# A change to a kernel

A Trainium2 kernel in raw Bass. Each change is traced through the code before it is run; then its result is given, and at the end why.

## The inputs

From the reference program:

~~~python
kernel_name = 'mk_vit_tower_cls_d1_tok_img1024_r4_618f38'
~~~

The reference program's inputs, by name, type and shape:

~~~text
x: float32 [32, 3, 96, 96]
cls_tok: float32 [1, 1, 256]
L0_tok_W: float32 [768, 256]
L0_tok_b: float32 [256]
L0_tok_cls_token: float32 [1, 1, 256]
L0_tok_pos_embedding: float32 [1, 37, 256]
L0_tok_gamma: float32 [256]
L0_tok_beta: float32 [256]
L0_attn_Wq: float32 [256, 512]
L0_attn_bq: float32 [512]
L0_attn_Wk: float32 [256, 512]
L0_attn_bk: float32 [512]
L0_attn_Wv: float32 [256, 512]
L0_attn_bv: float32 [512]
L0_attn_Wo: float32 [512, 256]
L0_attn_bo: float32 [256]
L0_attn_alpha: float32 [8, 64]
L0_attn_aug_param: float32 [1, 8, 64]
L0_attn_ln_scale: float32 [256]
L0_attn_ln_bias: float32 [256]
L0_ffn_wg: float32 [256, 8]
L0_ffn_w1: float32 [8, 256, 512]
L0_ffn_w3: float32 [8, 256, 512]
L0_ffn_w2: float32 [8, 512, 256]
~~~

## The kernel

This version passes the check below. Parts that the changes do not touch are left out, as marked.

~~~python
from contextlib import ExitStack
import concourse.bass as bass
from concourse import mybir
F32 = mybir.dt.float32
F16 = mybir.dt.float16
I32 = mybir.dt.int32
ALU = mybir.AluOpType
ACT = mybir.ActivationFunctionType
AX = mybir.AxisListType.X
P = 128
B = 32
C, SIDE, PATCH = 3, 96, 16
NPATCH = (SIDE // PATCH) ** 2
T = B * NPATCH
NSP = 2
S = NPATCH + NSP
E = 256
EK = E // P
D = C * PATCH * PATCH
DK = D // P
HEADS, HDIM = 8, 64
INNER = HEADS * HDIM
MK = INNER // P
NEXP = 8
HID = 512
HK = HID // P
CAP = 1024
TILES = T // P
SLOTS = TILES + 1
NCH = 3
TPC = TILES // NCH
CW = TPC * P
TC = NPATCH // NCH
COLS = NSP + T
SEG = TC + 1
BANK = 512
SX, SW, SY, SO, SXS, ST_ = 64.0, 256.0, 256.0, 64.0, 1024.0, 16.0
SA = 4096.0
SR = 128.0
TIE_BIG = 2048.0
BITS = 3
ROUNDS = 30 // BITS
NCAND = 2 ** BITS - 1
RAW = 3
K_ONES, K_W32, K_EARLIER, K_SAME, K_LOWER, K_SPEC = (i * P for i in range(6))
K_TRI = 6 * P
K_COEF = K_TRI + B
K_SPSEL = K_COEF + 2 * B
K_ID16 = K_SPSEL + 2
K_SPREAD = K_ID16 + P
K16 = K_SPREAD + INNER
R_BIAS, R_CLS, R_POS0 = NPATCH, NPATCH + 1, NPATCH + 2
RROWS = NPATCH + 3
K_IDENT = 0
K_BLK = K_IDENT + P
K_CHAN = K_BLK + MK * HEADS
K_WG = K_CHAN + 5 * MK
K32 = K_WG + EK * NEXP
V_GAMMA, V_BETA, V_BO, V_LNS, V_LNB = (i * E for i in range(5))
def slots_of(c):
    return list(range(0 if c == 0 else 1 + TPC * c, 1 + TPC * (c + 1)))
def col0(c):
    return 0 if c == 0 else NSP + CW * c
def width(c):
    return CW + (NSP if c == 0 else 0)
def slot_cols(s, c):
    if s == 0:
        return 0, NSP
    return (NSP if c == 0 else 0) + (s - 1 - TPC * c) * P, P
def vit_tower(nc, xT, cls_tok, tok_w, added, selectors, vectors, small, wqkv, wo, w13, w2, k16_in, cand_in,
              out_patch, out_spec):
    with ExitStack() as ctx:
        def sb(name, shape, dt=F32):
            return ctx.enter_context(nc.sbuf_tensor(name, shape, dt))
        def sem(name):
            return ctx.enter_context(nc.semaphore(name))
        bank = [ctx.enter_context(nc.psum_tensor(f"bank{i}", [P, BANK], F32)) for i in range(8)]
        raw_rows = nc.dram_tensor("raw_rows", (NEXP, T), F32, kind="Internal").ap()
        raw_rows_sp = nc.dram_tensor("raw_rows_sp", (NEXP, NSP), F32, kind="Internal").ap()
        score_rows = nc.dram_tensor("score_rows", (NEXP, T), F32, kind="Internal").ap()
        k16 = sb("k16", [P, K16], F16)
        k32 = sb("k32", [P, K32])
        cand = sb("cand", [P, ROUNDS, NCAND], I32)
        ident = k32[:, K_IDENT:K_IDENT + P]
        blk = k32[:, K_BLK:K_BLK + MK * HEADS].rearrange("p (m h) -> p m h", m=MK)
        bq, bk, bv, alpha, aug = (k32[:, K_CHAN + i * MK:K_CHAN + (i + 1) * MK] for i in range(5))
        wg = k32[:, K_WG:K_WG + EK * NEXP].rearrange("p (k e) -> p k e", k=EK)
        vec = sb("vec", [P, 5 * E])
        gam, bet, bob, lns, lnb = (vec[:, v:v + E] for v in (V_GAMMA, V_BETA, V_BO, V_LNS, V_LNB))
        bk_s, v_scale, v_bias, decay, aug_h, ez = (sb(n, [P, MK]) for n in
                                                   ("bk_s", "v_scale", "v_bias", "decay", "aug_h", "ez"))
        half32 = sb("half32", [P, 1])
        minus_half = sb("minus_half", [P, 4])
        eps_of = [sb("eps_tok", [P, 4]), sb("eps6", [P, 4]), sb("eps5", [P, 4])]
        zero16 = sb("zero16", [P, P], F16)
        cls_sb = sb("cls_sb", [1, E])
        add_rows = sb("add_rows", [RROWS, E])
        add_hi, add_lo = sb("add_hi", [RROWS, E], F16), sb("add_lo", [RROWS, E], F16)
        WMAX = CW + NSP
        wst = sb("wst", [P, 2, 3 * EK * HID])
        wh = sb("wh", [P, 2, 3 * EK * HID], F16)
        wl = sb("wl", [P, 2, 3 * EK * HID], F16)
        staged = wst[:].rearrange("p a n -> p (a n)")
        n_tw, n_qw, n_ow = DK * E, 3 * EK * INNER, MK * E
        tw = staged[:, 0:n_tw]
        qw = staged[:, n_tw:n_tw + n_qw]
        ow = staged[:, n_tw + n_qw:n_tw + n_qw + n_ow]
        def region(name, words):
            t, place = sb(name, [P, words]), [0]
            def at(shape, dt=F32, start=None):
                if start is not None:
                    place[0] = start
                n = 1
                for x in shape:
                    n *= x
                w = n if dt != F16 else (n + 1) // 2
                v = t[:, place[0]:place[0] + w]
                place[0] += w
                assert place[0] <= words, (name, place[0])
                if dt == F16:
                    v = v.bitcast(F16)
                if len(shape) == 1:
                    return v
                names = [f"a{i}" for i in range(len(shape))]
                return v.rearrange(f"p ({' '.join(names)}) -> p {' '.join(names)}",
                                   **{a: x for a, x in zip(names[1:], shape[1:])})
            return at
        at = region("front_weights", n_tw + n_qw + n_ow)
        twh, twl = at([n_tw], F16), at([n_tw], F16)
        qwh, qwl = at([n_qw], F16), at([n_qw], F16)
        owh, owl = at([n_ow], F16), at([n_ow], F16)
        Hh, Hl = at([2, HK, WMAX], F16, start=0), at([2, HK, WMAX], F16)
        rows = at([2, P])
        tri_e, sp_e = at([B, 2, NEXP], F16), at([B, 2, NEXP], F16)
        rank_sp = at([B, 2, NEXP])
        msp = at([B, 2, NEXP])
        ysp = at([EK, NEXP, NSP])
        def w13_of(w, par, which, k, m):
            o = (which * EK + k) * HID + m * P
            return w[:, par, o:o + P]
        def w2_of(w, par, m):
            o = 2 * EK * HID + m * E
            return w[:, par, o:o + E]
        def qkv_of(w, which, k, m):
            o = (which * EK + k) * INNER + m * P
            return w[:, o:o + P]
        H = sb("H", [P, SLOTS, E])
        Y = sb("Y", [P, SLOTS, E])
        y2T = sb("y2T", [P, EK, COLS])
        at = region("front", 16200)
        px = at([NCH, DK, CW])
        pxh, pxl = at([NCH, DK, CW], F16), at([NCH, DK, CW], F16)
        yTh, yTl = at([EK, WMAX], F16), at([EK, WMAX], F16)
        oTh, oTl = at([MK, WMAX], F16), at([MK, WMAX], F16)
        q0 = at([4, MK, WMAX], start=0)
        U, STt, DEC = (at([MK * B * SEG], start=NCH * DK * CW + i * MK * B * SEG) for i in range(3))
        Us, STs, DECs = (t.rearrange("p (m b t) -> p m b t", m=MK, b=B) for t in (U, STt, DEC))
        sB = at([2, COLS], start=0)
        OUT = at([TILES, E])
        xh1, xl1 = at([EK, COLS], F16), at([EK, COLS], F16)
        at = region("odd_chunk", 4 * MK * WMAX)
        selector = at([SLOTS * P], F16)
        q1 = at([4, MK, WMAX], start=0)
        X32 = at([EK, COLS], start=0)
        xh0, xl0 = at([EK, COLS], F16), at([EK, COLS], F16)
        sg, Tt = at([2, WMAX]), at([2, WMAX])
        prod = at([EK * NSP, B, NEXP], start=0)
        osum, osp = at([EK, NSP, B]), at([EK, NSP, B])
        q_, qk_, vp_, th_ = ([t[:, i] for t in (q0, q1)] for i in range(4))
        xh, xl = [xh0, xh1], [xl0, xl1]
        stats = sb("stats", [P, 4, 6])
        mean = [[sb(f"mean{k}{c}", [P, 4, 2]) for c in range(NCH)] for k in range(4)]
        rstd = [[sb(f"rstd{k}{c}", [P, 4]) for c in range(NCH)] for k in range(4)]
        shift = [[sb(f"shift{k}{c}", [P, 4]) for c in range(NCH)] for k in range(4)]
        var_eps = sb("var_eps", [P, 4])
        mx = sb("mx", [P, 4])
        dd = sb("dd", [P, 4, HEADS])
        ex = sb("ex", [P, 4, HEADS])
        sm = sb("sm", [P, 4])
        attn = sb("attn", [P, 4, HEADS])
        attn_hl = sb("attn_hl", [P, 4, 2, HEADS], F16)
        logits_T = sb("logits_T", [HEADS, WMAX])
        attn_T = sb("attn_T", [2 * HEADS, WMAX], F16)
        us2 = sb("us2", [P, MK, NSP])
        sp_state = sb("sp_state", [P, MK, NSP])
        sp_tmp = sb("sp_tmp", [P, MK])
        SC = sb("SC", [P, SLOTS, NEXP])
        SM = sb("SM", [P, TILES, NEXP])
        lo = sb("lo", [P, NEXP], I32)
        mid = sb("mid", [P, NCAND, NEXP], I32)
        ge = sb("ge", [P, SLOTS, NCAND, NEXP], F16)
        fl = sb("fl", [P, NCAND, NEXP])
        inc = sb("inc", [P, NEXP], I32)
        gt = sb("gt", [P, SLOTS, NEXP], F16)
        eq = sb("eq", [P, SLOTS, NEXP], F16)
        esum = sb("esum", [P, NEXP], F16)
        room = sb("room", [P, NEXP])
        allow = sb("allow", [P, SLOTS, NEXP])
        allow_sp = sb("allow_sp", [P, 2, NEXP], F16)
        asp = sb("asp", [P, 2, NEXP])
        keep = sb("keep", [P, TILES, NEXP])
        keep_s = sb("keep_s", [P, RAW, TILES])
        rows_sp = sb("rows_sp", [NEXP, NSP])
        h2sp = sb("h2sp", [P, EK, NSP])
        px_in = [sem(f"px_in{c}") for c in range(NCH)]
        tokw_in, added_in, selectors_in, cls_in, vec_in, k16_dma, small_in = (sem(n) for n in (
            "tokw_in", "added_in", "selectors_in", "cls_in", "vec_in", "k16_dma", "small_in"))
        qw_in, ow_in = sem("qw_in"), sem("ow_in")
        ew_in = [sem("ew_in0"), sem("ew_in1")]
        sB_in = [sem("sB_in0"), sem("sB_in1")]
        rows_out, out_done = sem("rows_out"), sem("out_done")
        filled, added_hi, added_lo = sem("filled"), sem("added_hi"), sem("added_lo")
        logits_T_mm, logits_T_ready = sem("logits_T_mm"), sem("logits_T_ready")
        tokw_hi, qw_hi, ow_hi = sem("tokw_hi"), sem("qw_hi"), sem("ow_hi")
# ... lines 215 to 217 left out
        tok_mm, tok_read = sem("tok_mm"), sem("tok_read")
        mean_ready, rstd_ready = sem("mean_ready"), sem("rstd_ready")
        h_ready, y_ready, bias_in = sem("h_ready"), sem("y_ready"), sem("bias_in")
        yT_mm, yT_hi, yT_lo = sem("yT_mm"), sem("yT_hi"), sem("yT_lo")
# ... lines 222 to 248 left out
        class Steps:
            def __init__(self, eng, s):
                self.eng, self.s, self.n = eng, s, 0
            def did(self, ins):
                self.n += 1
                ins.then_inc(self.s, 1)
            def wait(self):
                self.eng.wait_ge(self.s, self.n)
            def then(self, ins):
                self.did(ins)
                self.wait()
        ORDER = """A0 W0 B0 W1 T0 W2 Q00 A1 B1 W3 Q01 A2 Q02 Q03 T1 S0 Q10 L0 B2 Q11 R0 Q12 P0 Q13 T2 S1 O0
                   Q20 L1 N0 Q21 R1 Q22 P1 Q23 G0 S2 O1 L2 X0 H00 N1 H01 R2 G1 H02 P2 H03 X1 D0 O2 H10 N2
                   H11 G2 H12 X2 H13""".split()
        WEIGHTS_AT = "Q20 Q21 R1 Q22 Q23 G0".split()
        NORMS = [({"A": 0, "B": 1, "O": 2, "N": 3}[x[0]], int(x[1])) for x in ORDER if x[0] in "ABON"]
        def norm_count(which, c):
            return NORMS.index((which, c)) + 1
        def before(stage, kinds):
            return sum(x[0] in kinds for x in ORDER[:ORDER.index(stage)])
        def slots_until(c):
            return slots_of(c)[-1] + 1
        def units(unit, loop):
            for j in range(2, NCH * RAW + 1):
                unit(j // NCH, j // NCH % 2, j % NCH)
            with loop(0, (NEXP - 1 - RAW) // 2) as pair:
                for i in range(2):
                    e, par = pair * 2 + (RAW + i), (RAW + i) % 2
                    unit(e, par, 1)
                    unit(e, par, 2)
                    unit(e + 1, 1 - par, 0)
            for c in (1, 2):
                unit(NEXP - 1, (NEXP - 1) % 2, c)
        def rounds_at(n):
            return [r for r in (n - 2 * HK,) if 0 <= r < ROUNDS]
        def token_pieces(static, e, i):
            if static and e == NEXP - 1:
                return []
            if static and e == 0:
                return [2 * (i - 9), 2 * (i - 9) + 1] if i >= 9 else []
            return [i - 4] if 4 <= i <= 9 else []
        def hidden_bank(static, e, i, which):
            if static and e == 0 and i < 2 * HK:
                return bank[(2, 6)[which]]
            if static and e < 2:
                return bank[5 + which]
            return bank[5 + (2 * i + which) % 3]
        TOK_PLACE = [(s // 2, s % 2) for s in range(SLOTS)]
        TOK_DONE = [max(s for s in range(SLOTS) if TOK_PLACE[s][0] == b_) + 1 for b_, _ in TOK_PLACE]
        def tok_out(s):
            b_, half = TOK_PLACE[s]
            return bank[b_][:, half * E:(half + 1) * E]
        def sums(i):
            return bank[(i + 1) // 2][:, (i + 1) % 2 * E:][:, 0:E]
# ... lines 303 to 317 left out
            def load_expert(e, par):
                sp.dma_start(wst[:, par, 0:2 * EK * HID], w13[e]).then_inc(ew_in[par], 16)
                sp.dma_start(wst[:, par, 2 * EK * HID:], w2[e]).then_inc(ew_in[par], 16)
# ... lines 321 to 335 left out
                             ).then_inc(sB_in[par], 16)
            def load_weights(e, par):
                sp.wait_ge(ew_lo, (e - 1) * 6)
                sp.dma_start(wst[:, par, 0:2 * EK * HID], w13[e]).then_inc(ew_in[par], 16)
                sp.dma_start(wst[:, par, 2 * EK * HID:], w2[e]).then_inc(ew_in[par], 16)
            load_weights(2, 0)
            load_weights(3, 1)
            sp.wait_ge(rows_ready, 1)
            sp.dma_start(score_rows.rearrange("e (s n) -> s e n", n=P), rows[0:TILES * NEXP, 1, :]
                         ).then_inc(rows_out, 16)
            sp.wait_ge(rows_out, 48)
            def load_scores(e, par):
                sp.wait_ge(xs_ready, (e - 2) * NCH)
                sp.dma_start(sB[:, par, NSP:], score_rows[bass.ds(e, 1), :].to_broadcast([P, T])
                             ).then_inc(sB_in[par], 16)
                sp.dma_start(sB[:, par, 0:NSP], raw_rows_sp[bass.ds(e, 1), :].to_broadcast([P, NSP])
                             ).then_inc(sB_in[par], 16)
            load_scores(3, 1)
            with sp.Fori(2, NEXP // 2) as pair:
                for par in range(2):
                    e = pair * 2 + par
                    load_weights(e, par)
                    load_scores(e, par)
            for i in range(TILES // 3):
                sp.wait_ge(out_ready, 3 * (i + 1))
                sp.dma_start(out_patch[:, 3 * i:3 * i + 3], OUT[:, 3 * i:3 * i + 3]).then_inc(out_done, 16)
            sp.wait_ge(osp_ready, 1)
            sp.dma_start(out_spec, osp).then_inc(out_done, 16)
            sp.wait_ge(out_done, 16 * (1 + TILES // 3))
        def y2T_bank(c, k):
            return bank[7] if c else bank[6 + k]
        @block.gpsimd
        def _(pool):
            G = nc.gpsimd
            steps = Steps(pool, pool_step)
            pool.dma_start(cls_sb[:], cls_tok).then_inc(cls_in, 16)
            G.memset(lo[:], 0).then_inc(filled, 1)
            G.memset(half32[:], SO / 2).then_inc(filled, 1)
            G.memset(zero16[:], 0.0).then_inc(filled, 1)
            G.memset(minus_half[:], -0.5).then_inc(filled, 1)
            G.memset(eps_of[0][:], 1e-5 * (SX * SW) ** 2).then_inc(filled, 1)
            G.memset(eps_of[1][:], 1e-6).then_inc(filled, 1)
            G.memset(eps_of[2][:], 1e-5).then_inc(filled, 1)
            pool.wait_ge(filled, 7)
            pool.wait_ge(vec_in, 16)
            def norm(which, c):
                ns = len(slots_of(c))
                m, r, b = mean[which][c], rstd[which][c], shift[which][c]
                pool.wait_ge(mean_ready, norm_count(which, c))
                steps.then(G.tensor_tensor(var_eps[:, 0:ns], m[:, 0:ns, 1], eps_of[(0, 2, 1, 2)[which]][:, 0:ns], ALU.add))
                steps.then(G.tensor_tensor(r[:, 0:ns], var_eps[:, 0:ns], minus_half[:, 0:ns], ALU.pow))
                if which % 2 == 0:
                    G.tensor_copy(var_eps[:, 0:ns], r[:, 0:ns]).then_inc(rstd_ready, 1)
                else:
                    steps.then(G.tensor_tensor(b[:, 0:ns], m[:, 0:ns, 0], r[:, 0:ns], ALU.mult))
                    G.tensor_scalar(b[:, 0:ns], b[:, 0:ns], -1.0, 0.0, ALU.mult, ALU.add).then_inc(rstd_ready, 1)
            def weights_hi(e, par):
                if isinstance(e, int):
                    pool.wait_ge(ew_in[par], 32 * (e // 2 + 1))
                else:
                    pool.wait_ge(ew_in[par], (e - par) * 16 + 32)
                    pool.sem_inc(pool_step, 1)
                G.tensor_scalar(wh[:, par], wst[:, par], SW, 0.0, ALU.mult, ALU.add).then_inc(ew_hi, 1)
            for stage in ORDER:
                c = int(stage[1])
                if stage[0] == "W":
                    continue
                sl = slots_of(c)
                ns, s0, w = len(sl), sl[0], width(c)
                if stage[0] in "ABON":
                    norm({"A": 0, "B": 1, "O": 2, "N": 3}[stage[0]], c)
                elif stage[0] == "T":
                    pool.wait_ge(y_ready, slots_until(c))
                    G.tensor_tensor(H[:, s0:s0 + ns, :], H[:, s0:s0 + ns, :],
                                    lnb.unsqueeze(1).to_broadcast([P, ns, E]), ALU.add).then_inc(bias_in, 1)
                elif stage[0] == "P":
                    pool.wait_ge(sig_ready, c + 1)
                    for m in range(0, MK, 2 if c == NCH - 1 else 1):
                        pool.wait_ge(qs_ready, MK * c + m + 1)
                        G.tensor_tensor(qk_[c % 2][:, m, 0:w], qk_[c % 2][:, m, 0:w], th_[c % 2][:, m, 0:w],
                                        ALU.add).then_inc(o_ready, 1)
                if stage == "S1":
                    weights_hi(0, 0)
                if stage == "O1":
                    weights_hi(1, 1)
            def scaled_tokens(e, par):
                pool.wait_ge(sB_in[par], (32 * (e // 2) + (32 if par else 0)) if isinstance(e, int)
                             else (e - par) * 16 + (32 if par else 0))
                for c in range(NCH):
                    a, w = col0(c), width(c)
                    for k in range(EK):
                        ins = G.tensor_tensor(X32[:, k, a:a + w], y2T[:, k, a:a + w], sB[:, par, a:a + w],
                                              ALU.mult)
                    ins.then_inc(xs_ready, 1)
            def next_expert(e, par):
                pool.wait_ge(xs_hi, e * (NCH * EK))
                pool.wait_ge(xs_lo, e * (NCH * EK))
                scaled_tokens(e, par)
                pool.wait_ge(dn_mm, (e - 1) * NCH)
                weights_hi(e, par)
            pool.wait_ge(xs_hi, NCH * EK)
            pool.wait_ge(xs_lo, NCH * EK)
            scaled_tokens(1, 1)
            next_expert(2, 0)
            next_expert(3, 1)
            with pool.Fori(2, NEXP // 2) as pair:
                for par in range(2):
                    next_expert(pair * 2 + par, par)
        @block.scalar
        def _(act):
            A = nc.scalar
            act.wait_ge(tokw_in, 16)
            A.activation(twh, tw, ACT.Copy, scale=SW).then_inc(tokw_hi, 1)
            for c in range(NCH):
                act.wait_ge(px_in[c], 16)
                for k in (0, DK // 2):
                    A.activation(pxh[:, c, k:k + DK // 2], px[:, c, k:k + DK // 2], ACT.Copy, scale=SX
                                 ).then_inc(px_hi, 1)
                if c == 0:
                    act.wait_ge(added_in, 16)
                    A.activation(add_hi[:], add_rows[:], ACT.Copy, scale=SR).then_inc(added_hi, 1)
            act.wait_ge(qw_in, 16)
            for i in range(3):
                a = i * EK * INNER
                A.activation(qwh[:, a:a + EK * INNER], qw[:, a:a + EK * INNER], ACT.Copy, scale=SW
                             ).then_inc(qw_hi, 1)
            act.wait_ge(ow_in, 16)
            A.activation(owh, ow, ACT.Copy, scale=SW).then_inc(ow_hi, 1)
            act.wait_ge(small_in, 16)
            A.activation(ez[:], alpha, ACT.Tanh, scale=0.5).then_inc(chan_e, 1)
            act.wait_ge(filled, 7)
            def tokens_hi(par, piece):
                c, k = piece // EK, piece % EK
                a, w = col0(c), width(c)
                A.activation(xh[par][:, k, a:a + w], X32[:, k, a:a + w], ACT.Copy, scale=SXS).then_inc(xs_hi, 1)
            def hidden(e, par, c, m):
                static = isinstance(e, int)
                w, j = width(c), e * NCH + c
                n, i = j * HK + m, c * HK + m
                act.wait_ge(g_mm, n + 1)
                if not static or n >= 2:
                    act.wait_ge(t_ready, n - 1)
                A.activation(sg[:, m % 2, 0:w], hidden_bank(static, e, i, 0)[:, 0:w], ACT.Silu,
                             scale=1.0 / (SXS * SW)).then_inc(silu_ready, 1)
                for piece in token_pieces(static, e, i):
                    act.wait_ge(xs_ready, e * NCH + piece // EK + 1)
                    if piece == 0 and not (static and e == 0):
                        act.wait_ge(u_mm, e * (NCH * HK))
                    tokens_hi(1 - par, piece)
                act.wait_ge(t_ready, n + 1)
                if not static or j >= 2:
                    act.wait_ge(dn_mm, j - 1)
                A.activation(Hh[:, (par + c) % 2, m, 0:w], Tt[:, m % 2, 0:w], ACT.Copy).then_inc(h_hi, 1)
                if static and n == 19:
                    act.wait_ge(rows_mm, 1)
                    A.activation(rows[0:TILES * NEXP, 1, :], bank[7][0:TILES * NEXP, 0:P], ACT.Copy
                                 ).then_inc(rows_ready, 1)
                    A.activation(asp[:], bank[7][:, P:P + 2 * NEXP].rearrange("p (t e) -> p t e", e=NEXP),
                                 ACT.Copy).then_inc(asp_ready, 1)
            for stage in ORDER:
                c, par = int(stage[1]), int(stage[1]) % 2
                w, sl = width(c), slots_of(min(c, NCH - 1))
                ns, s0 = len(sl), sl[0]
                q, vp, th = q_[par], vp_[par], th_[par]
                if stage[0] in "BN":
                    which, done = (1, y_ready) if stage[0] == "B" else (3, y2_ready)
                    act.wait_ge(rstd_ready, norm_count(which, c))
                    for i, s in enumerate(sl):
                        A.activation(Y[:, s, :], H[:, s, :], ACT.Identity, bias=shift[which][c][:, i:i + 1],
                                     scale=rstd[which][c][:, i:i + 1]).then_inc(done, 1)
# ... lines 506 to 511 left out
                elif stage[0] == "Q":
# ... lines 513 to 522 left out
                    A.activation(q[:, m, 0:w], bank[0][:, 0:w], ACT.Identity, bias=bq[:, m:m + 1],
                                 scale=1.0 / (SY * SW)).then_inc(q_read, 1)
                    act.wait_ge(v_mm, n + 1)
                    A.activation(vp[:, m, 0:w], bank[2][:, 0:w], ACT.Identity, bias=v_bias[:, m:m + 1],
# ... lines 527 to 539 left out
                elif stage[0] == "L":
                    act.wait_ge(logit_sub, c + 1)
                    A.activation(ex[:, 0:ns], dd[:, 0:ns], ACT.Exp, scale=HDIM ** -0.5 / (SY * SW)
                                 ).then_inc(exp_ready, 1)
                elif stage[0] == "R":
# ... lines 545 to 549 left out
                elif stage[0] == "P":
                    if c:
                        act.wait_ge(wo_mm, s0)
                    for m in range(MK):
                        if c < NCH - 1:
                            act.wait_ge(o_ready, MK * c + m + 1)
                        elif m % 2:
                            act.wait_ge(o_odd, m // 2 + 1)
                        else:
                            act.wait_ge(o_ready, MK * c + m // 2 + 1)
                        A.activation(oTh[:, m, 0:w], qk_[par][:, m, 0:w], ACT.Copy).then_inc(o_hi, 1)
# ... lines 561 to 578 left out
            def unit(e, par, c):
                for m in range(HK):
                    hidden(e, par, c, m)
            units(unit, act.Fori)
        @block.vector
        def _(dve):
            V = nc.vector
            steps = Steps(dve, dve_step)
            def low_half(out, src, scale, hi):
                return V.scalar_tensor_tensor(out=out, in0=src, scalar=scale, in1=hi, op0=ALU.mult,
                                              op1=ALU.subtract)
            def norm_stats(src, which, c):
                ns = len(slots_of(c))
                for i in range(ns):
                    steps.did(V.bn_stats(stats[:, i, :], src(i)))
                steps.wait()
                for i in range(ns):
                    ins = V.bn_aggr(mean[which][c][:, i, :], stats[:, i, :])
                ins.then_inc(mean_ready, 1)
                dve.wait_ge(mean_ready, norm_count(which, c))
            def softmax_front(logits, ns):
                steps.then(V.tensor_reduce(mx[:, 0:ns], logits, AX, ALU.max))
                return V.tensor_tensor(dd[:, 0:ns], logits, mx[:, 0:ns].unsqueeze(2).to_broadcast([P, ns, HEADS]),
                                       ALU.subtract)
            def softmax_back(out, ns):
                steps.then(V.tensor_reduce(sm[:, 0:ns], ex[:, 0:ns], AX, ALU.add))
                steps.then(V.reciprocal(sm[:, 0:ns], sm[:, 0:ns]))
                return V.tensor_tensor(out, ex[:, 0:ns], sm[:, 0:ns].unsqueeze(2).to_broadcast([P, ns, HEADS]),
                                       ALU.mult)
            def tokens_lo(par, piece):
                c, k = piece // EK, piece % EK
                a, w = col0(c), width(c)
                low_half(xl[par][:, k, a:a + w], X32[:, k, a:a + w], SXS, xh[par][:, k, a:a + w]
                         ).then_inc(xs_lo, 1)
            def weights_lo(par, i):
                a = i * HID
                low_half(wl[:, par, a:a + HID], wst[:, par, a:a + HID], SW, wh[:, par, a:a + HID]
                         ).then_inc(ew_lo, 1)
            dve.wait_ge(tokw_hi, 1)
            low_half(twl, tw, SW, twh).then_inc(tokw_lo, 1)
            for c in range(NCH):
                for i in range(2):
                    k = i * (DK // 2)
                    dve.wait_ge(px_hi, 2 * c + i + 1)
                    low_half(pxl[:, c, k:k + DK // 2], px[:, c, k:k + DK // 2], SX, pxh[:, c, k:k + DK // 2]
                             ).then_inc(px_lo, 1)
                if c == 0:
                    dve.wait_ge(added_hi, 1)
                    low_half(add_lo[:], add_rows[:], SR, add_hi[:]).then_inc(added_lo, 1)
            def find_ties():
                cut = lo[:].bitcast(F32).unsqueeze(1).to_broadcast([P, SLOTS, NEXP])
                steps.did(V.tensor_tensor(gt[:], SC[:], cut, ALU.is_gt))
                steps.then(V.tensor_tensor(eq[:], SC[:], cut, ALU.is_equal))
                with nc.allow_low_precision(reason="a count up to nine: exact in float16"):
                    V.tensor_reduce(esum[:], eq[:, 1:].rearrange("p s e -> p e s"), AX, ALU.add
                                    ).then_inc(tie_ready, 1)
            def find_special_ties():
                dve.wait_ge(tie_ready, 1)
                tri = k16[:, K_TRI:K_TRI + B]
                coef = k16[:, K_COEF:K_COEF + 2 * B].rearrange("p (b t) -> p b t", t=2)
                for t in range(2):
                    V.tensor_tensor(tri_e[:, :, t], tri.unsqueeze(2).to_broadcast([P, B, NEXP]),
                                    esum[:].unsqueeze(1).to_broadcast([P, B, NEXP]), ALU.mult)
                    ins = V.tensor_tensor(sp_e[:, :, t], coef[:, :, t:t + 1].to_broadcast([P, B, NEXP]),
                                          eq[:, 0:1].to_broadcast([P, B, NEXP]), ALU.mult)
                ins.then_inc(tie_ready, 1)
            def take():
                dve.wait_ge(rank_mm, 1)
                steps.then(V.tensor_scalar(room[:], bank[7][:, 0:NEXP], -1.0, float(CAP), ALU.mult, ALU.add))
                steps.then(V.tensor_tensor(allow[:], eq[:], room[:].unsqueeze(1).to_broadcast([P, SLOTS, NEXP]),
                                           ALU.mult))
                steps.then(V.scalar_tensor_tensor(out=allow[:], in0=gt[:], scalar=TIE_BIG, in1=allow[:],
                                                  op0=ALU.mult, op1=ALU.add))
                V.tensor_tensor(keep[:], bank[7][:, 128:128 + TILES * NEXP].rearrange("p (s e) -> p s e", e=NEXP),
                                allow[:, 1:], ALU.is_lt).then_inc(rank_read, 1)
# ... lines 654 to 657 left out
                for e in range(RAW):
                    steps.did(V.tensor_scalar(keep_s[:, e], keep[:, :, e], 1.0 / (ST_ * SW), None, ALU.mult))
                V.tensor_tensor(SM[:], SC[:, 1:], keep[:], ALU.mult).then_inc(sm_ready, 1)
            def copy_special_ranks():
                dve.wait_ge(rank_sp_mm, 1)
                V.tensor_copy(rank_sp, bank[7][:, :].rearrange("p (b t e) -> p b t e", b=B, t=2)
                              ).then_inc(rank_sp_read, 1)
            def take_specials():
                dve.wait_ge(asp_ready, 1)
                dve.wait_ge(rank_sp_read, 1)
                for t in range(2):
                    steps.did(V.tensor_tensor(msp[:, :, t], rank_sp[:, :, t], asp[:, t:t + 1].to_broadcast([P, B, NEXP]),
                                              ALU.is_lt))
            def sum_tile(e, i):
                if i in (0, 3, 5):
                    last = {0: 1, 3: 2, 5: 3}[i]
                    dve.wait_ge(dn_mm, NCH * (NEXP - 1 if e is None else e) + last)
                    steps.wait()
                src = sums(i)
                dst = OUT[:, i, :]
                if e == 0:
                    ins = V.scalar_tensor_tensor(out=dst, in0=src, scalar=keep_s[:, 0, i:i + 1],
                                                 in1=H[:, 1 + i, :], op0=ALU.mult, op1=ALU.add)
                elif e is not None:
                    ins = V.scalar_tensor_tensor(out=dst, in0=src, scalar=keep_s[:, e, i:i + 1], in1=dst,
                                                 op0=ALU.mult, op1=ALU.add)
                else:
                    ins = V.scalar_tensor_tensor(out=dst, in0=src, scalar=1.0 / (ST_ * SW), in1=dst,
                                                 op0=ALU.mult, op1=ALU.add)
                ins.then_inc(out_ready if e is None else sums_read, 1)
            def special_sums(first, count, done):
                spec = bank[0][:, 0:EK * NEXP * NSP].rearrange("p (k e t) -> p k e t", k=EK, e=NEXP)
                V.tensor_scalar(ysp[:, :, first:first + count], spec[:, :, first:first + count], 1.0 / (ST_ * SW),
                                None, ALU.mult).then_inc(done, 1)
            def beside(n):
# ... lines 693 to 706 left out
            def round_front(r):
                steps.then(V.tensor_tensor(mid[:], lo[:].unsqueeze(1).to_broadcast([P, NCAND, NEXP]),
                                           cand[:, r].unsqueeze(2).to_broadcast([P, NCAND, NEXP]), ALU.bitwise_or))
                V.tensor_tensor(ge[:].rearrange("p s c e -> p c s e"),
                                SC[:].unsqueeze(1).to_broadcast([P, NCAND, SLOTS, NEXP]),
                                mid[:].bitcast(F32).unsqueeze(2).to_broadcast([P, NCAND, SLOTS, NEXP]),
                                ALU.is_ge).then_inc(ge_ready, 1)
            def round_back(r):
                dve.wait_ge(count_mm, r + 1)
                V.tensor_scalar(fl[:], bank[7][:, 0:NCAND * NEXP].rearrange("p (c e) -> p c e", e=NEXP),
                                float(CAP), 2.0 ** (BITS * (ROUNDS - 1 - r)), ALU.is_ge, ALU.mult
                                ).then_inc(flags_read, 1)
                dve.wait_ge(flags_read, r + 1)
                with nc.allow_low_precision(reason="a few equal powers of two: exact in int32"):
                    steps.then(V.tensor_reduce(inc[:], fl[:].rearrange("p c e -> p e c"), AX, ALU.add))
                steps.then(V.tensor_tensor(lo[:], lo[:], inc[:], ALU.bitwise_or))
            def hidden(e, par, c, m):
                static = isinstance(e, int)
# ... lines 725 to 730 left out
                V.scalar_tensor_tensor(out=Tt[:, m % 2, 0:w], in0=hidden_bank(static, e, i, 1)[:, 0:w],
                                       scalar=ST_ / (SXS * SW), in1=sg[:, m % 2, 0:w], op0=ALU.mult,
                                       op1=ALU.mult).then_inc(t_ready, 1)
                if static:
                    for r in rounds_at(n):
                        round_back(r)
                        if r + 1 < ROUNDS:
                            round_front(r + 1)
                        else:
                            find_ties()
                    if n == 18:
# ... lines 742 to 756 left out
            for stage in ORDER:
# ... lines 758 to 761 left out
                if stage == "W3":
                    dve.wait_ge(ow_hi, 1)
                    low_half(owl, ow, SW, owh).then_inc(ow_lo, 1)
                elif stage[0] == "W":
                    a = c * EK * INNER
                    dve.wait_ge(qw_hi, c + 1)
                    low_half(qwl[:, a:a + EK * INNER], qw[:, a:a + EK * INNER], SW, qwh[:, a:a + EK * INNER]
                             ).then_inc(qw_lo, 1)
                    if c == 0:
                        dve.wait_ge(chan_e, 1)
                        steps.then(V.tensor_scalar(decay[:], ez[:], 0.5, 0.5, ALU.mult, ALU.add))
                        steps.then(V.tensor_scalar(ez[:], ez[:], -0.5, 0.5, ALU.mult, ALU.add))
                        steps.did(V.tensor_scalar(v_scale[:], ez[:], 1.0 / (SY * SW * SA), None, ALU.mult))
                        steps.did(V.scalar_tensor_tensor(out=v_bias[:], in0=ez[:], scalar=1.0 / SA, in1=bv,
                                                         op0=ALU.mult, op1=ALU.mult))
                        steps.did(V.tensor_scalar(bk_s[:], bk, SY * SW, None, ALU.mult))
                        V.tensor_scalar(aug_h[:], aug, 0.5, None, ALU.mult).then_inc(chan_ready, 1)
                elif stage[0] == "A":
                    dve.wait_ge(tok_mm, max(TOK_DONE[s] for s in sl))
                    norm_stats(lambda i: tok_out(s0 + i), 0, c)
                elif stage[0] == "B":
# ... lines 783 to 786 left out
                    dve.wait_ge(tok_read, slots_until(c))
                    dve.wait_ge(rstd_ready, norm_count(0, c))
                    for i, s in enumerate(sl):
                        steps.did(V.scalar_tensor_tensor(out=H[:, s, :], in0=H[:, s, :],
                                                         scalar=rstd[0][c][:, i:i + 1], in1=bet, op0=ALU.mult,
                                                         op1=ALU.add))
                    steps.wait()
                    if c == 0:
                        dve.wait_ge(cls_in, 16)
                        steps.then(V.tensor_copy(H[0:1, 0, :], cls_sb[0:1, :]))
                    norm_stats(lambda i: H[:, s0 + i, :], 1, c)
                elif stage[0] == "T":
# ... lines 799 to 801 left out
                elif stage[0] == "Q":
# ... lines 803 to 808 left out
                    V.scalar_tensor_tensor(out=qk[:, m, 0:w], in0=bank[1][:, 0:w], scalar=bk_s[:, m:m + 1],
                                           in1=q[:, m, 0:w], op0=ALU.add, op1=ALU.mult).then_inc(qk_ready, 1)
                    if n == 2:
                        steps.then(V.tensor_copy(DECs, decay[:].unsqueeze(2).unsqueeze(3)
                                                 .to_broadcast([P, MK, B, SEG])))
                        steps.did(V.memset(DECs[:, :, :, 0], 0.0))
                elif stage[0] == "L":
# ... lines 816 to 818 left out
                    dve.wait_ge(exp_ready, c + 1)
                    steps.then(softmax_back(attn[:, 0:ns], ns))
                    steps.then(V.tensor_scalar(attn_hl[:, 0:ns, 0], attn[:, 0:ns], SA, None, ALU.mult))
                    low_half(attn_hl[:, 0:ns, 1], attn[:, 0:ns], SA, attn_hl[:, 0:ns, 0]).then_inc(attn_ready, 1)
                elif stage[0] == "R":
                    off = NSP if c == 0 else 0
                    if c:
                        steps.did(V.tensor_copy(Us[:, :, :, 0], STs[:, :, :, SEG - 1]))
# ... lines 827 to 836 left out
                    if c == 0:
                        steps.wait()
                        steps.did(V.tensor_copy(sp_state[:, :, 0], us2[:, :, 0]))
                        steps.then(V.tensor_tensor(sp_tmp[:], us2[:, :, 0], decay[:], ALU.mult))
                        steps.then(V.tensor_tensor(sp_state[:, :, 1], us2[:, :, 1], sp_tmp[:], ALU.add))
                        steps.did(V.tensor_copy(Us[:, :, :, 0], sp_state[:, :, 1:2].to_broadcast([P, MK, B])))
                    steps.wait()
                    dve.wait_ge(u_ready, MK * (c + 1))
                    steps.then(V.tensor_tensor_scan(STt, DEC, U, 0.0, ALU.mult, ALU.add))
                    if c == 0:
                        steps.did(V.scalar_tensor_tensor(out=qk[:, :, 0:NSP], in0=q[:, :, 0:NSP], scalar=SO,
# ... lines 848 to 855 left out
                elif stage[0] == "P":
                    if c == NCH - 1:
                        dve.wait_ge(sig_ready, c + 1)
                        for m in range(1, MK, 2):
                            V.tensor_tensor(qk[:, m, 0:w], qk[:, m, 0:w], th[:, m, 0:w], ALU.add
                                            ).then_inc(o_odd, 1)
                        dve.wait_ge(o_odd, MK // 2)
# ... lines 863 to 866 left out
                elif stage[0] == "O":
                    for s in sl:
                        dve.wait_ge(wo_mm, s + 1)
                        V.scalar_tensor_tensor(out=Y[:, s, :], in0=bank[3 + s % 2][:, 0:E],
                                               scalar=1.0 / (SO * SW), in1=bob, op0=ALU.mult,
                                               op1=ALU.add).then_inc(wo_read, 1)
                    dve.wait_ge(wo_read, slots_until(c))
                    norm_stats(lambda i: Y[:, s0 + i, :], 2, c)
                elif stage[0] == "N":
# ... lines 876 to 879 left out
                    steps.wait()
                    dve.wait_ge(rstd_ready, norm_count(2, c))
                    dve.wait_ge(bias_in, c + 1)
                    for i, s in enumerate(sl):
                        steps.did(V.scalar_tensor_tensor(out=H[:, s, :], in0=Y[:, s, :],
                                                         scalar=rstd[2][c][:, i:i + 1], in1=H[:, s, :],
                                                         op0=ALU.mult, op1=ALU.add))
                    steps.wait()
                    norm_stats(lambda i: H[:, s0 + i, :], 3, c)
# ... lines 889 to 908 left out
            def unit(e, par, c):
                for m in range(HK):
                    hidden(e, par, c, m)
# ... lines 912 to 924 left out
            steps.wait()
            steps.then(V.tensor_reduce(osum.rearrange("p k t b -> p (k t b)"),
                                       prod.rearrange("p x b e -> p (x b) e"), AX, ALU.add))
            V.tensor_tensor(osp, osum, h2sp[:].unsqueeze(3).to_broadcast([P, EK, NSP, B]), ALU.add
                            ).then_inc(osp_ready, 1)
        @block.tensor
        def _(pe):
            mm = nc.tensor.matmul
            def cut_products(out, pairs, start=True, stop=True, free=False):
                for i, ((ah, al), (bh, bl)) in enumerate(pairs):
                    mm(out, ah, bh, start=start and i == 0, stop=False, skip_group_check=free)
                    mm(out, ah, bl, start=False, stop=False, skip_group_check=free)
                    ins = mm(out, al, bh, start=False, stop=stop and i == len(pairs) - 1,
                             skip_group_check=free)
                return ins
            def const(at_):
                return k16[:, at_:at_ + P]
            def count(r):
                if r:
                    pe.wait_ge(flags_read, r)
                else:
                    pe.wait_ge(raw_ready, 3)
                pe.wait_ge(ge_ready, r + 1)
                for s in range(SLOTS):
                    ins = mm(bank[7][:, 0:NCAND * NEXP], const(K_ONES) if s else const(K_W32),
                             ge[:, s].rearrange("p c e -> p (c e)"), start=s == 0, stop=s == SLOTS - 1)
                ins.then_inc(count_mm, 1)
            def beside(n):
                if n == 18:
                    pe.wait_ge(tie_ready, 1)
                    pe.wait_ge(flags_read, ROUNDS)
                    for s in range(SLOTS):
                        mm(bank[7][:, 0:NEXP], const(K_ONES) if s else const(K_W32), gt[:, s], start=s == 0,
                           stop=s == SLOTS - 1)
                    rank = bank[7][:, 128:128 + TILES * NEXP]
# ... lines 960 to 980 left out
            ZEROED = [(0, 1), (2, 3), (4,)]
            def zero_sums(banks):
                for b_ in banks:
                    mm(bank[b_][:, :], zero16[:], k16[:, 0:BANK], start=True, stop=False,
                       skip_group_check=True)
            def down(e, par, c):
# ... lines 987 to 992 left out
                if static and e < RAW:
                    if e == 0:
                        for s_ in (q_read, qk_ready, v_read, u_ready):
                            pe.wait_ge(s_, MK * NCH)
                        if c:
                            pe.wait_ge(wo_read, SLOTS)
                    else:
                        pe.wait_ge(sums_read, (e - 1) * (TILES + 1) + (4, 8, 10)[c])
                    zero_sums(ZEROED[c])
                jb = (par + c) % 2
                off = NSP if c == 0 else 0
                for i in range(TPC):
                    a = off + i * P
# ... lines 1006 to 1009 left out
                if c == 0:
                    for k in range(EK):
                        o = k * NEXP * NSP
                        dst = (bank[0][:, o + e * NSP:o + (e + 1) * NSP] if static
                               else bank[0][:, bass.ds(e * NSP + o, NSP)])
                        ins = cut_products(dst, [((w2_of(wh, par, m)[:, k * P:(k + 1) * P],
                                                   w2_of(wl, par, m)[:, k * P:(k + 1) * P]),
# ... lines 1017 to 1019 left out
            def hidden(e, par, c, m):
# ... lines 1021 to 1037 left out
                for which, done in ((0, g_mm), (1, u_mm)):
# ... lines 1039 to 1043 left out
                    elif which == 0:
                        pe.wait_ge(t_ready, n - 1)
                    else:
                        pe.wait_ge(silu_ready, n)
                    cut_products(hidden_bank(static, e, i, which)[:, 0:w],
# ... lines 1049 to 1055 left out
            def bank5_free(stage):
                for kind, read, each in (("S", logits_T_ready, 1), ("L", logit_sub, 1), ("R", attn_T_ready, 1),
                                         ("G", gate_sub, 1), ("X", x0_ready, EK)):
                    if before(stage, kind):
                        pe.wait_ge(read, each * before(stage, kind))
# ... lines 1061 to 1077 left out
            for stage in ORDER:
# ... lines 1079 to 1093 left out
                elif stage[0] == "Q":
# ... lines 1095 to 1099 left out
                    for which, done, free in ((0, q_mm, q_read), (1, k_mm, qk_ready), (2, v_mm, v_read)):
                        if n:
                            pe.wait_ge(free, n)
                        else:
                            pe.wait_ge(qw_lo, which + 1)
                        if n == 0 and which == 2:
# ... lines 1106 to 1196 left out
            def unit(e, par, c):
                for m in range(HK):
                    hidden(e, par, c, m)
                if c:
                    down(e, par, c - 1)
                else:
                    down(e - 1, 1 - par, NCH - 1)
                if isinstance(e, int) and (e, c) == (RAW, 0):
                    pe.wait_ge(sums_read, RAW * (TILES + 1))
                    zero_sums(range(5))
            units(unit, pe.Fori)
            down(NEXP - 1, (NEXP - 1) % 2, NCH - 1)
def shape_constants():
# ... lines 1210 to 1230 left out
    for s in range(1, SLOTS):
        selectors[p // B + (P // B) * (s - 1), s, p] = SX * SW / SR
        selectors[R_BIAS, s] = SX * SW / SR
    selectors[R_CLS:R_POS0 + 1, 0, 1] = SX * SW / SR
    k32 = np.zeros((P, K32), np.float32)
# ... lines 1236 to 1240 left out
    cand = np.tile(((np.arange(NCAND) + 1)[None, :] << step[:, None])[None], (P, 1, 1)).astype(np.int32)
    return k16, k32, cand, selectors.reshape(RROWS, -1)
def kernel(x, cls_tok, L0_tok_W, L0_tok_b, L0_tok_cls_token, L0_tok_pos_embedding, L0_tok_gamma, L0_tok_beta,
# ... lines 1244 to 1249 left out
    def rows(w, k):
        w = np.asarray(w)
        return w.reshape(k, P, -1).transpose(1, 0, 2)
    def channels(*vs):
        return np.stack([np.asarray(v).reshape(MK, P).T for v in vs], 1)
# ... lines 1255 to 1264 left out
    ins = dict(
        xT=px.reshape(DK, P, NCH, CW).transpose(1, 2, 0, 3), cls_tok=np.asarray(cls_tok).reshape(1, E),
        tok_w=rows(L0_tok_W, DK).reshape(P, -1), selectors=selectors,
        added=np.concatenate([pos[1:], np.asarray(L0_tok_b).reshape(1, E),
                              np.asarray(L0_tok_cls_token).reshape(1, E), pos[0:1]]),
        vectors=np.concatenate([np.asarray(v) for v in (L0_tok_gamma, L0_tok_beta, L0_attn_bo,
# ... lines 1271 to 1276 left out
    for name, a in ins.items():
        a = np.ascontiguousarray(a)
        arrays[name] = a
        args[name] = nc.dram_tensor(name, a.shape, mybir.dt.from_np(a.dtype), kind="ExternalInput").ap()
    args["out_patch"] = nc.dram_tensor("out_patch", (P, TILES, E), F32, kind="ExternalOutput").ap()
    args["out_spec"] = nc.dram_tensor("out_spec", (P, EK, NSP, B), F32, kind="ExternalOutput").ap()
# ... lines 1283 to 1289 left out
~~~

## The check

Each version is built for the chip and then run in the instruction-level simulator with its race detector on. The run must end, and the outputs must be finite and agree with the reference within bounds. A version can fail by a data race, a semaphore race, a deadlock, NaN or inf, wrong values, a read of memory that it has not written, or a refusal by the build. The simulator fills memory that was never written with NaN and refuses most reads of bytes that still belong to an earlier tile.

## Change 1, to the kernel above

~~~diff
--- before.py
+++ after.py
@@ -90,8 +90,6 @@
         bk_s, v_scale, v_bias, decay, aug_h, ez = (sb(n, [P, MK]) for n in
                                                    ("bk_s", "v_scale", "v_bias", "decay", "aug_h", "ez"))
         half32 = sb("half32", [P, 1])
-        minus_half = sb("minus_half", [P, 4])
-        eps_of = [sb("eps_tok", [P, 4]), sb("eps6", [P, 4]), sb("eps5", [P, 4])]
         zero16 = sb("zero16", [P, P], F16)
         cls_sb = sb("cls_sb", [1, E])
         add_rows = sb("add_rows", [RROWS, E])
@@ -172,7 +170,6 @@
         mean = [[sb(f"mean{k}{c}", [P, 4, 2]) for c in range(NCH)] for k in range(4)]
         rstd = [[sb(f"rstd{k}{c}", [P, 4]) for c in range(NCH)] for k in range(4)]
         shift = [[sb(f"shift{k}{c}", [P, 4]) for c in range(NCH)] for k in range(4)]
-        var_eps = sb("var_eps", [P, 4])
         mx = sb("mx", [P, 4])
         dd = sb("dd", [P, 4, HEADS])
         ex = sb("ex", [P, 4, HEADS])
@@ -372,23 +369,19 @@
             G.memset(lo[:], 0).then_inc(filled, 1)
             G.memset(half32[:], SO / 2).then_inc(filled, 1)
             G.memset(zero16[:], 0.0).then_inc(filled, 1)
-            G.memset(minus_half[:], -0.5).then_inc(filled, 1)
-            G.memset(eps_of[0][:], 1e-5 * (SX * SW) ** 2).then_inc(filled, 1)
-            G.memset(eps_of[1][:], 1e-6).then_inc(filled, 1)
-            G.memset(eps_of[2][:], 1e-5).then_inc(filled, 1)
-            pool.wait_ge(filled, 7)
+            pool.wait_ge(filled, 3)
             pool.wait_ge(vec_in, 16)
             def norm(which, c):
                 ns = len(slots_of(c))
                 m, r, b = mean[which][c], rstd[which][c], shift[which][c]
                 pool.wait_ge(mean_ready, norm_count(which, c))
-                steps.then(G.tensor_tensor(var_eps[:, 0:ns], m[:, 0:ns, 1], eps_of[(0, 2, 1, 2)[which]][:, 0:ns], ALU.add))
-                steps.then(G.tensor_tensor(r[:, 0:ns], var_eps[:, 0:ns], minus_half[:, 0:ns], ALU.pow))
-                if which % 2 == 0:
-                    G.tensor_copy(var_eps[:, 0:ns], r[:, 0:ns]).then_inc(rstd_ready, 1)
-                else:
+                eps = (1e-5 * (SX * SW) ** 2, 1e-5, 1e-6, 1e-5)[which]
+                ins = G.tensor_scalar(r[:, 0:ns], m[:, 0:ns, 1], eps, -0.5, ALU.add, ALU.pow)
+                if which % 2:
+                    steps.then(ins)
                     steps.then(G.tensor_tensor(b[:, 0:ns], m[:, 0:ns, 0], r[:, 0:ns], ALU.mult))
-                    G.tensor_scalar(b[:, 0:ns], b[:, 0:ns], -1.0, 0.0, ALU.mult, ALU.add).then_inc(rstd_ready, 1)
+                    ins = G.tensor_scalar(b[:, 0:ns], b[:, 0:ns], -1.0, 0.0, ALU.mult, ALU.add)
+                ins.then_inc(rstd_ready, 1)
             def weights_hi(e, par):
                 if isinstance(e, int):
                     pool.wait_ge(ew_in[par], 32 * (e // 2 + 1))
@@ -463,7 +456,7 @@
             A.activation(owh, ow, ACT.Copy, scale=SW).then_inc(ow_hi, 1)
             act.wait_ge(small_in, 16)
             A.activation(ez[:], alpha, ACT.Tanh, scale=0.5).then_inc(chan_e, 1)
-            act.wait_ge(filled, 7)
+            act.wait_ge(filled, 3)
             def tokens_hi(par, piece):
                 c, k = piece // EK, piece % EK
                 a, w = col0(c), width(c)
~~~

### Trace

1. The hunks in order.
 - Hunk 1 drops the SBUF tensors `minus_half` and the three in `eps_of`, each [P, 4] F32.
 - Hunk 2 drops `var_eps`, [P, 4].
 - Hunk 3 drops four Pool memsets and lowers `pool.wait_ge(filled, 7)` to 3.
 - Hunk 3 also rewrites `norm`. The add and the pow become one `G.tensor_scalar` with immediates into `rstd`, the trailing `tensor_copy` goes, and the `pool_step` and `rstd_ready` increments move.
 - Hunk 4 lowers the Scalar engine's `filled` wait from 7 to 3.

2. Removed names. In the printed lines `minus_half`, `eps_of` and `var_eps` are read only in the old `norm`. The new one names `m`, `r`, `b`, `eps` and `ins`, all bound inside the function. SBUF use only shrinks.

3. The count on `filled`. Three increments remain: `G.memset(lo[:], 0)`, `G.memset(half32[:], SO / 2)` and `G.memset(zero16[:], 0.0)`. Is a threshold of 3 both reachable and sufficient? It equals the total, so it is met only when all three have landed. Both printed waiters ask for 3. Any other waiter would sit in lines left out, on which no verdict can rest. The bytes that others need from this block (`lo` for the Vector engine, `half32`, `zero16` for the Tensor engine) are still written before the Pool passes its own wait. Any order that reaches those readers through `rstd_ready` therefore survives.

4. Operands of the new instruction: `G.tensor_scalar(r[:, 0:ns], m[:, 0:ns, 1], eps, -0.5, ALU.add, ALU.pow)`. `m` is [P, 4, 2] in SBUF, so `m[:, 0:ns, 1]` is [P, ns] with step 2, a shape the old add already read. `r` is [P, 4] in SBUF. No PSUM operand appears, so the ban on Pool access to PSUM is not touched. The argument order (out, in, scalar, scalar, op0, op1) matches the retained `G.tensor_scalar(b[:, 0:ns], b[:, 0:ns], -1.0, 0.0, ALU.mult, ALU.add)`. Pow on this engine was already in the old tensor-tensor form. The Trainium skill does not say whether pow is allowed as a second op here; that leaves a small doubt about the build and no printed line against it.

5. Values. The result is (variance + eps) to the power -0.5, with add first.
 - Old selection: `eps_of[(0, 2, 1, 2)[which]]`. which=0 gives 1e-5·(64·256)², about 2684.35; which=1 gives 1e-5; which=2 gives 1e-6; which=3 gives 1e-5.
 - New tuple: the same four values in the same order.
 - The old intermediate was stored as fp32. Keeping it inside the engine changes at most rounding. A variance is nonnegative and eps is positive, so the base stays positive and no NaN arises.

6. First trip, A0 (which=0, c=0). `slots_of(0)` is range(0, 4), because TILES = 1152/128 = 9 and TPC = 3, so ns=4. The Pool waits `mean_ready` for 1. One instruction writes `rstd[0][0][:, 0:4]`, and `ins.then_inc(rstd_ready, 1)` is attached to that writer. The Vector engine's stage B0 waits `rstd_ready` for `norm_count(0, 0)` = 1 and then reads `rstd[0][c][:, i:i + 1]`. Previously the increment rode on a copy after a waited pow; now it rides on the producer, so completion of the bytes is what is signalled. `steps.n` stays at 0.

7. B0 (which=1). The Pool waits `mean_ready` for 2.
 - `steps.then(ins)` puts `pool_step` to 1 when `rstd[1][0]` has landed and waits for it.
 - The mult reads `r`, writes `b`, takes `pool_step` to 2 and is waited for.
 - The last `tensor_scalar` negates `b` in place and increments `rstd_ready` to 2.

 Is any instruction given two increments? `ins` is rebound before the final `ins.then_inc`, so the first instruction carries only `pool_step` and the last only `rstd_ready`. The Scalar engine waits for 2 and reads both `shift` and `rstd`. `r` completed before the last instruction was issued, and `b` is the last instruction's own output. Both are covered.

8. Middle and last trips. The order from ORDER is A0 B0 A1 B1 A2 B2 O0 N0 O1 N1 O2 N2. Six even norms add nothing to `pool_step` and six odd ones add 2 each, so the final count is 12. Each wait equals the running Python count, so none is short or unreachable. `rstd_ready` rises once per norm to 12. For N2, `norm_count(3, 2)` = 12, which agrees. For O1 and N1, slots 4 to 6 give ns=3; reads and writes both use `0:ns`.

9. With fewer waits, can two increments of `rstd_ready` arrive out of order? A0's writer is not waited for before B0's work, but all increments come from the Pool. The Trainium skill's TensorE page describes GpSimd as strict FIFO per Q7 core. Every core thus finishes the earlier instruction before the later one, and completion needs all eight cores, so counts rise in issue order. Further, the mean that B0 needs comes from the Vector engine, whose B0 stage first waits for A0's count. The same holds for O0 before N0, which waits for `norm_count(2, c)`. From B0 to A1, the next increment comes from a later FIFO instruction.

10. The skill's GPSIMD page warns that a Pool instruction may start before other cores finish the previous one. Which neighbours lost a wait? The removed waits guarded `var_eps` and `r` chains that no longer exist. Each remaining chain (`r` to `b`, `b` to `b`) keeps its `steps.then`. Every (which, c) has its own `rstd`, `shift` and `mean`, so no buffer is reused between norms. The old `var_eps` reuse between norms disappears with it.

11. Other Pool neighbours. Stage T writes `H` after `y_ready`, stage P writes `qk_` after `sig_ready` and `qs_ready`, and `weights_hi` reads `wst` after `ew_in`. None names a norm buffer or uses `steps` for order. The loop's `pool.sem_inc(pool_step, 1)` runs after all norms, and no printed wait on `pool_step` follows it.

12. Could the Scalar engine proceed too early with 3? The values it could have needed from the dropped memsets were read only by the Pool. `half32` is among the three still counted.

13. Weighing. No printed fault remains. The riskiest new access is the Vector engine's read of `rstd[0][c]` straight after the fused instruction, closed by `ins.then_inc(rstd_ready, 1)` on that writer and `dve.wait_ge(rstd_ready, norm_count(0, c))`. The residual doubts are a stale `filled` count of 7 in a line left out and the legality of pow as a second op. The forecast is a pass.

Verdict before the run: it passes the check (chance of passing: 90 in 100).

### Result

The version was refused by the build.

~~~text
AssertionError: tensor_scalar on nc.gpsimd: op0=add and op1=pow must each be one of bypass, add, subtract, mult, max, min, is_equal, is_gt, is_ge, is_le, is_lt, the Pool engine's TENSOR_SCALAR op set (neuron-cc: NCC_IXCG966 "Instruction engine check failed (Pool)"; a bit-vector op pair is a Vector-engine-only form there, NCC_IBIR766). not_equal and the bit-vector ops run on nc.vector.tensor_scalar; divide, pow, mod and abs_max on neither engine's tensor_scalar
  line 1276, in kernel: vit_tower(nc, **args)
  line 364, in vit_tower: @block.gpsimd
  line 399, in _: norm({"A": 0, "B": 1, "O": 2, "N": 3}[stage[0]], c)
  line 379, in norm: ins = G.tensor_scalar(r[:, 0:ns], m[:, 0:ns, 1], eps, -0.5, ALU.add, ALU.pow)
~~~

## Trying a fix

The message refuses the new `G.tensor_scalar(r[:, 0:ns], m[:, 0:ns, 1], eps, -0.5, ALU.add, ALU.pow)` (its line 379), first met through the `norm` call at line 399. It lists the ops that Pool `tensor_scalar` takes: add is among them, pow is not, and pow is barred from the Vector engine's form too. Hunk 3 set this off by folding pow out of `G.tensor_tensor`, a form the passing kernel used. Step 4 only doubted the build. No other printed `tensor_scalar` uses pow. This repair keeps pow in `tensor_tensor`, whose exponent is a tensor, so `minus_half` and its memset return and `filled` totals 4. The add can keep its immediate `eps` and write `r`, so `eps_of`, `var_eps` and the trailing copy stay removed. Pow reads what the add wrote, so the add needs `steps.then`.

~~~diff
--- before.py
+++ after.py
@@ -91,4 +91,5 @@
                                                    ("bk_s", "v_scale", "v_bias", "decay", "aug_h", "ez"))
         half32 = sb("half32", [P, 1])
+        minus_half = sb("minus_half", [P, 4])
         zero16 = sb("zero16", [P, P], F16)
         cls_sb = sb("cls_sb", [1, E])
@@ -370,5 +371,6 @@
             G.memset(half32[:], SO / 2).then_inc(filled, 1)
             G.memset(zero16[:], 0.0).then_inc(filled, 1)
-            pool.wait_ge(filled, 3)
+            G.memset(minus_half[:], -0.5).then_inc(filled, 1)
+            pool.wait_ge(filled, 4)
             pool.wait_ge(vec_in, 16)
             def norm(which, c):
@@ -377,5 +379,6 @@
                 pool.wait_ge(mean_ready, norm_count(which, c))
                 eps = (1e-5 * (SX * SW) ** 2, 1e-5, 1e-6, 1e-5)[which]
-                ins = G.tensor_scalar(r[:, 0:ns], m[:, 0:ns, 1], eps, -0.5, ALU.add, ALU.pow)
+                steps.then(G.tensor_scalar(r[:, 0:ns], m[:, 0:ns, 1], eps, 0.0, ALU.add, ALU.add))
+                ins = G.tensor_tensor(r[:, 0:ns], r[:, 0:ns], minus_half[:, 0:ns], ALU.pow)
                 if which % 2:
                     steps.then(ins)
@@ -457,5 +460,5 @@
             act.wait_ge(small_in, 16)
             A.activation(ez[:], alpha, ACT.Tanh, scale=0.5).then_inc(chan_e, 1)
-            act.wait_ge(filled, 3)
+            act.wait_ge(filled, 4)
             def tokens_hi(par, piece):
                 c, k = piece // EK, piece % EK
~~~

Add is in the listed op set, and pow returns to the form that built before. The add is waited for before pow overwrites `r` in place, and `rstd_ready` still rises only when the last writer completes. Even norms now add 1 to `pool_step` and odd norms 3, 24 in all, matched by the Python count. Both printed waits on `filled` ask for its total of 4. The remaining risk is a waiter in a left-out line or a semaphore-order fault the build hid; a pass is likely. Chance of passing: 92 in 100.

The patched version passed the check.

The pass confirms that `tensor_scalar` with `ALU.add, ALU.add` and `tensor_tensor` with pow, in place on `r`, both build, and that the counts and waits hold together; the patched version was not run on a chip. The patch cures the fault for the check. It gives up the single fused instruction and the removal of `minus_half`. No run tested the raised `filled` waits alone. The printed lines show no other place to mend.

## Why change 1 failed

What decides the case is that an op is legal per instruction and engine, and the build's message gives the rule for this pair. Before the change, pow on the Pool appeared in the printed lines only in `G.tensor_tensor`, with its exponent read from the filled `minus_half`. The rule on `tensor_scalar` does not reach that form.

On a chip. The build refuses this version, so no program exists and nothing reaches a chip.

The trace in hindsight. Step 4 went wrong. It reached the right instruction, left the legality of pow as a small doubt and passed on. It drew support from "Pow on this engine was already in the old tensor-tensor form", which treats two instructions as sharing one op set. The retained `G.tensor_scalar` on `b` showed argument order, and legality for mult and add alone.

The printed code held a hint. The old `norm` read its constants from the filled `minus_half` and `eps_of`, while the same function used immediates in its last `tensor_scalar`. Every Pool `tensor_scalar` printed in the kernel before the change uses mult and add alone. The hint is weak, since the eps add, whose op is in the set, read a filled tensor too.

Step 13 kept the doubt as residual, yet ranked the read of `rstd[0][c]` as the riskiest access and gave 90. The recounts for the refused version hold in steps 3 and 8: `filled` at 3, `pool_step` at 12 after the norms, `rstd_ready` at 12. In the patched version they are 4, 24 and 12, and its pass showed no second fault behind the refusal.

To carry over. When a change folds a `tensor_tensor` op into an immediate of `tensor_scalar`, check each of the two ops against that instruction's own op set on that engine. A legal `tensor_tensor` pow on the Pool says nothing of `tensor_scalar`.
